# A change to a kernel

A Trainium2 kernel in raw Bass. Each change is traced through the code before it is run; then its result is given, and at the end why.

## The inputs

From the reference program:

~~~python
kernel_name = 'mk_adaln_d1_jaxref_r8_61d2ea'
~~~

The reference program's inputs, by name, type and shape:

~~~text
L0_attn_x: float32 [4, 512, 128]
L0_attn_Wd_q_w: float32 [128, 64]
L0_attn_Wd_q_b: float32 [64]
L0_attn_Wu_q_w: float32 [64, 128]
L0_attn_Wu_q_b: float32 [128]
L0_attn_Wq_r_w: float32 [64, 128]
L0_attn_Wq_r_b: float32 [128]
L0_attn_Wk_r_w: float32 [128, 128]
L0_attn_Wk_r_b: float32 [128]
L0_attn_Wd_kv_w: float32 [128, 64]
L0_attn_Wd_kv_b: float32 [64]
L0_attn_Wu_k_w: float32 [64, 128]
L0_attn_Wu_k_b: float32 [128]
L0_attn_Wu_v_w: float32 [64, 128]
L0_attn_Wu_v_b: float32 [128]
L0_attn_Wo_w: float32 [128, 128]
L0_attn_Wo_b: float32 [128]
L0_ffn_Wg: float32 [128, 8]
L0_ffn_W1: float32 [8, 128, 512]
L0_ffn_b1: float32 [8, 512]
L0_ffn_W2: float32 [8, 512, 128]
L0_ffn_b2: float32 [8, 128]
L0_c: float32 [4, 128]
L0_wmod: float32 [128, 768]
~~~

## The kernel

This version passes the check below. Parts that the changes do not touch are left out, as marked.

~~~python
import numpy as np
import concourse.bass as bass
from concourse import mybir
from contextlib import ExitStack
NB, L, D = 4, 512, 128
NT = NB * L
NH, HD = 16, 8
DC = 64
TC = L // 128
NS = NB * NH // 4
NE, FF, CAP = 8, 512, 2
TOP = NT * CAP // NE
FC = FF // 128
SC = TOP // 128
SCALE = 1.0 / 12.0
EPS = 1e-5
PART_Q = [0, 0, 0, 1, 1, 2]
PART_K = [1, 0, 2, 0, 1, 0]
PR = 8 * len(PART_Q)
HW = D + NE + D
ROUNDS = 15
EXACT = 10
EXP_BANKS = [(4, 5)[n] if n < 2 else (4, 5, 7)[(n + 1) % 3] for n in range(2 * 2 * TC)]
TURN_BANKS, LAST_TURN = (0, 2), 7
CHUNKS, SLOT_BANK = ((0, 2), (2, NE)), (2, 6)
M_GA, M_SB, M_CB, M_GB = range(4)
def build(nc, t, out):
    fp32, bf16, fp16, i32 = mybir.dt.float32, mybir.dt.bfloat16, mybir.dt.float16, mybir.dt.int32
    ACT = mybir.ActivationFunctionType
    ALU = mybir.AluOpType
    AX = mybir.AxisListType
    ds = bass.ds
    qs_dram = nc.dram_tensor("q_parts", [NB, len(PART_Q), 2, HD, 8, L], bf16, kind="Internal").ap()
    ks_dram = nc.dram_tensor("k_parts", [NB, len(PART_Q), 2, HD, 8, L], bf16, kind="Internal").ap()
    rows_dram = nc.dram_tensor("rows", [NT, HW], fp32, kind="Internal").ap()
    ctx = ExitStack()
    with ctx:
        def sb(name, shape, dt=fp32):
            return ctx.enter_context(nc.sbuf_tensor(name, shape, dt))
        def sem(name):
            return ctx.enter_context(nc.semaphore(name))
        X = sb("X", [128, NB * TC, D])
        cT = sb("cT", [D, NB])
        wmod = sb("wmod", [D, 6 * D])
        w_x = sb("w_x", [D, 3 * D])
        w_ct = sb("w_ct", [128, 5 * D])
# ... lines 47 to 53 left out
        wg_wide = sb("wg_wide", [D, 15 + 128])
        ident = sb("ident", [128, 128])
        se = sb("se", [D, 4, NB])
        modcol = sb("modcol", [D, 4, NB])
# ... lines 58 to 66 left out
        MQ, EK, MK, EQ = (sb(n, [128, 2, 2, L], bf16) for n in ("MQ", "EK", "MK", "EQ"))
# ... lines 68 to 71 left out
        PT = big[:, :].rearrange("p (u j c q) -> p u j c q", u=2, j=4, c=TC)
        VA = sb("VA", [128, 2, TC, 4, 32])
# ... lines 74 to 76 left out
        def carve():
            at = [0]
            def view(*shape, dt=fp32):
                n = int(np.prod(shape)) * (4 if dt in (fp32, i32) else 2) // 4
                v = big[:, at[0]:at[0] + n]
                at[0] += n
                assert at[0] <= 2 * 4 * TC * L
                v = v if dt == fp32 else v.bitcast(dt)
                names = "abcd"[:len(shape)]
                return v.rearrange(f"p ({' '.join(names)}) -> p {' '.join(names)}", **dict(zip(names, shape)))
            return view
# ... lines 88 to 93 left out
        def flat(buf, letters):
            axes = " ".join(letters)
            return buf[:].rearrange(f"p {axes} -> p ({axes})")
# ... lines 97 to 108 left out
        NSEG = 128 // NE
        NSEG_ACT = 13
# ... lines 111 to 129 left out
        tok32, warm = sb("tok32", [128, NSEG]), sb("warm", [128, 1])
        ones = sb("ones", [128, 128])
        ps = ctx.enter_context(nc.psum_tensor("ps", [128, 8, 512], fp32))
        l_x = [sem(f"l_x{b}") for b in range(NB)]
# ... lines 134 to 167 left out
        s_next, s_reach, s_found = sem("s_next"), sem("s_reach"), sem("s_found")
        s_one_ab, s_slot, s_idx, s_ones = sem("s_one_ab"), sem("s_slot"), sem("s_idx"), sem("s_ones")
        l_w1 = [sem(f"l_w1_{u}") for u in range(2)]
        l_w2 = [sem(f"l_w2_{u}") for u in range(2)]
# ... lines 172 to 176 left out
        def max_bank(u, n):
            return 2 * ((u + n + (n >= TC)) % 2)
        @block.sync
        def _(sp):
            sp.dma_start(cT[:], t["cT"]).then_inc(l_c, 16)
            sp.dma_start(wmod[:], t["wmod"]).then_inc(l_c, 16)
            sp.dma_start(ident[:], t["ident"]).then_inc(l_id, 16)
            for b in range(NB):
                sp.dma_start(X[:, b * TC:(b + 1) * TC, :],
# ... lines 186 to 199 left out
            def store_parts(b, u):
                for buf, dram, order, done, w in ((kp, ks_dram, PART_K, s_kl, w_k),
                                                  (qp, qs_dram, PART_Q, s_ql, w_q)):
                    sp.wait_ge(done, b + 1)
                    places = dram[b].rearrange("j a d h t -> (a d h) j t")
                    for p in range(3):
                        at = [j for j in range(len(order)) if order[j] == p]
                        step = at[1] - at[0] if len(at) > 1 else 1
                        sp.dma_start(
                            places[:, at[0]:at[-1] + 1:step, :],
                            buf[:, u, p, :].unsqueeze(1).to_broadcast([128, len(at), L])).then_inc(w[u], 16)
            def load_group(s, kbuf, qbuf, slot, done):
                for buf, part in ((kbuf, ks_dram), (qbuf, qs_dram)):
                    for half in range(2):
                        if isinstance(s, int):
                            src = part[s // 4:s // 4 + 1, :, half, :, 2 * (s % 4):2 * (s % 4) + 2, :]
                        else:
                            src = part[ds(s // 4, 1), :, half, :, ds((s % 4) * 2, 2), :]
                        rows = slice(64 * half, 64 * half + PR)
                        sp.dma_start(buf[rows, slot], src.rearrange("o j d i t -> (o j) d (i t)")).then_inc(done, 16)
            def load_max(s, slot):
                sp.wait_ge(s_parts, s + 1)
                for half in range(2):
                    for p in range(3):
                        r = 64 * half + PR + p
                        sp.dma_start(EQ[r:r + 1, slot].rearrange("p i q -> p (i q)"),
                                     mxp[8 * half:8 * half + 8, slot, p, :]).then_inc(l_e[slot], 16)
            def step(s, u, more_max=True, more=True):
                if more_max:
                    sp.wait_ge(s_mx, 8 * (s + 2))
                    load_group(s + 3, MK, MQ, 1 - u, l_m[1 - u])
                if more:
                    if not (isinstance(s, int) and s == 0):
                        sp.wait_ge(s_sc, 16 * s)
                    load_group(s + 1, EK, EQ, 1 - u, l_e[1 - u])
                    load_max(s + 1, 1 - u)
# ... lines 236 to 248 left out
            for u in range(2):
                sp.wait_ge(w_k[u], 16 + 96)
                sp.wait_ge(w_q[u], 16 + 96)
            step(0, 0)
            step(1, 1)
            with sp.Fori(1, NS // 2 - 2) as it:
                step(it * 2, 0)
                step(it * 2 + 1, 1)
            step(12, 0)
            step(13, 1, more_max=False)
            step(14, 0, more_max=False)
            sp.wait_ge(s_gate, 2)
            for b in range(NB):
# ... lines 262 to 271 left out
            def load_expert(e, u):
                if isinstance(e, int):
                    a, b = t["w1"][e], t["w2"][e]
                else:
                    a = t["w1"][ds(e, 1)].rearrange("o h f -> (o h) f")
                    b = t["w2"][ds(e, 1)].rearrange("o f h -> (o f) h")
                    sp.wait_ge(s_up, (e - 1) * FC)
                sp.dma_start(w1s[:, u, :], a).then_inc(l_w1[u], 16)
                if not isinstance(e, int):
                    sp.wait_ge(s_dn, (e - 1) * 2)
                sp.dma_start(w2s[:, u, :, :], b.rearrange("(c p) h -> p c h", p=128)).then_inc(l_w2[u], 16)
# ... lines 283 to 288 left out
        def _(pool):
# ... lines 290 to 302 left out
            nc.gpsimd.memset(VA[:, :, :, :, HD:HD + 1], 1.0).then_inc(s_prep, 1)
            nc.gpsimd.memset(ones[:], 1.0).then_inc(s_ones, 1)
            nc.gpsimd.memset(wg_wide[:], 0.0).then_inc(s_prep, 1)
            pool.wait_ge(s_prep, 3)
# ... lines 307 to 309 left out
            def rotate_q(b):
                pool.wait_ge(s_qt, b + 2)
                nc.gpsimd.tensor_tensor(qad[:], qcs[:], qss[:], ALU.add).then_inc(s_qad, 1)
            def parts_q(b, u, more=True):
                pool.wait_ge(s_qad, b + 2)
                pool.wait_ge(s_u, b + 2)
                nc.gpsimd.tensor_tensor(qf[:], qad[:], qu[:], ALU.add).then_inc(s_qf, 1)
                pool.wait_ge(s_qf, b + 2)
                pool.wait_ge(s_qh, b + 1)
                nc.gpsimd.tensor_tensor(qr[:], qf[:], qp[:, u, 0, :], ALU.subtract).then_inc(s_qr, 1)
                if more:
                    rotate_q(b + 1)
                pool.wait_ge(s_qm, b + 1)
                nc.gpsimd.tensor_tensor(qp[:, u, 2, :], qr[:], qp[:, u, 1, :], ALU.subtract).then_inc(s_ql, 1)
# ... lines 324 to 327 left out
            parts_q(NB - 2, 0)
            parts_q(NB - 1, 1, more=False)
            pool.wait_ge(s_prep, 2)
            def values(s, u):
                if not (isinstance(s, int) and s < 2):
                    pool.wait_ge(s_pv, s - 1)
                pool.sem_inc(s_held, 1)
                src = (Vall[:, s // 4, s % 4] if isinstance(s, int)
                       else Vall[:, ds(s // 4, 1), ds(s % 4, 1)].rearrange("p a b c d -> p (a b c) d"))
                nc.gpsimd.tensor_copy(VA[:, u, :, :, 0:HD],
                                      src.rearrange("p c (j d) -> p c j d", d=HD)).then_inc(s_va, 1)
# ... lines 339 to 368 left out
            def rstd_2(b):
                t4 = slice(b * TC, (b + 1) * TC)
                pool.wait_ge(s_v2, b + 1)
                nc.gpsimd.tensor_tensor(rstd2[:, t4], var2[:, t4], mhalf[:, 0:TC], ALU.pow).then_inc(s_r2, 1)
            def rows_2(b):
                pool.wait_ge(s_xn2, b + 1)
                rows = rw[:, b * TC:(b + 1) * TC, 0:D]
                scale, shift = (modrow[:, b:b + 1, m * D:(m + 1) * D].to_broadcast([128, TC, D]) for m in (M_CB, M_SB))
                nc.gpsimd.tensor_tensor(rows, xn2[:, b % 2], scale, ALU.mult).then_inc(s_xm2, 1)
                pool.wait_ge(s_xm2, b + 1)
                nc.gpsimd.tensor_tensor(rows, rows, shift, ALU.add).then_inc(s_h2, 1)
# ... lines 380 to 389 left out
            def gather(e, tiles=range(SC)):
                if e >= 2 and tiles[0] == 0:
                    pool.wait_ge(s_gg, e - 1)
                for c in tiles:
                    pool.indirect_dma_start(
                        out=ex[:, e % 2, c, :], out_offset=None, in_=rows_dram,
                        in_offset=bass.IndirectOffsetOnAxis(ap=idx[:, e, c:c + 1], axis=0)).then_inc(g_in[e % 2], 16)
            def scatter(e):
                if e > 0:
                    pool.wait_ge(w_sc[(e - 1) % 2], (e - 1) // 2 * 64 + 64)
                for c in range(SC):
                    if c % (SC // 2) == 0:
                        pool.wait_ge(s_yo, 2 * e + c // (SC // 2) + 1)
                    pool.indirect_dma_start(
                        out=out_rows, out_offset=bass.IndirectOffsetOnAxis(ap=idx[:, e, c:c + 1], axis=0),
                        in_=ys[:, e % 2, c, :], in_offset=None, compute_op=ALU.add).then_inc(w_sc[e % 2], 16)
# ... lines 406 to 422 left out
        def _(act):
            act.wait_ge(l_c, 32)
            nc.scalar.activation(se[:, 0, :], cT[:], ACT.Exp, scale=-1.0).then_inc(s_silu, 1)
            def modrow_out(b):
                act.wait_ge(s_mod, b + 2)
                nc.scalar.activation(modrow[:, b, :], ps[:, 2 + b % 2, :], ACT.Copy).then_inc(s_modr, 1)
# ... lines 429 to 431 left out
            def h_out(b):
                act.wait_ge(s_T, b + 1)
                nc.scalar.activation(hT[:, b, :], ps[:, 6 + b % 2, :], ACT.Identity,
                                     bias=modcol[:, 0, b:b + 1], scale=modcol[:, 1, b:b + 1]).then_inc(s_hT, 1)
            def ct_out(b):
                act.wait_ge(s_CT, b + 1)
                nc.scalar.activation(ct[:, b, :], ps[:, b % 2, :], ACT.Identity, bias=bcol[:, 0:1]).then_inc(s_ct, 1)
# ... lines 439 to 462 left out
            def max_out(s):
                act.wait_ge(s_mt, s + 1)
                if not (isinstance(s, int) and s == 0):
                    act.wait_ge(s_parts, s)
                nc.scalar.activation(mxn[:], ps[0:16, 7, 0:128], ACT.Copy).then_inc(s_mn, 1)
            def out_copy(s):
                act.wait_ge(s_pv, s + 1)
                if not (isinstance(s, int) and s == 0):
                    act.wait_ge(s_ot, s)
                nc.scalar.activation(osb[:], ps[:, 6, :], ACT.Copy).then_inc(s_oe, 1)
            def gates_out(b):
                act.wait_ge(s_gl, b + 1)
                cols = slice(b * TC * NE, (b + 1) * TC * NE)
                nc.scalar.activation(ge[:, cols], ps[:, 1, cols], ACT.Exp, scale=-1.0).then_inc(s_ge, 1)
            def step(s, u, prev=True, more_max=True, last=False, banks=EXP_BANKS):
                for n in range(16):
                    if n == 0 and prev:
                        out_copy(s - 2)
                    if n == 2 and more_max:
                        max_out(s + 1)
                    if n == 9 and last:
                        out_copy(14)
                    if n in (7, 13) and last:
                        gates_out(n // 8)
                    i, kc, half = n // 8, (n // 2) % 4, n % 2
                    if n == 0 and not (isinstance(s, int) and s < 2):
                        act.wait_ge(s_pv, s - 1)
                    act.wait_ge(s_sc, 16 * s + n + 1)
                    nc.scalar.activation(PT[:, u, 2 * i + half, kc, :], ps[:, banks[n], :], ACT.Exp,
                                         scale=SCALE).then_inc(s_ex, 1)
            max_out(0)
            max_out(1)
            step(0, 0, prev=False, more_max=False)
            step(1, 1, prev=False)
            with act.Fori(1, NS // 2 - 1) as it:
                step(it * 2, 0)
                step(it * 2 + 1, 1)
            step(14, 0, banks=(4, 5) * 8)
            step(15, 1, more_max=False, last=True, banks=(4, 5) * 8)
            out_copy(15)
            gates_out(2)
# ... lines 504 to 507 left out
            nc.scalar.activation(tok32[:], tok16[:], ACT.Copy).then_inc(s_tok, 1)
            act.wait_ge(s_ones, 1)
            nc.scalar.activation(warm[:], ones[:, 0:1], ACT.Gelu)
            for n, (first, last) in enumerate(CHUNKS):
                if n == 1:
# ... lines 513 to 522 left out
            def gelu(e, u):
                if not (isinstance(e, int) and e < 2):
                    act.wait_ge(s_dn, (e - 1) * 2)
                for f in range(FC):
                    act.wait_ge(s_up, e * FC + f + 1)
                    bias = b1c[:, e, f:f + 1] if isinstance(e, int) else b1c[:, ds(e, 1), f]
                    nc.scalar.activation(hid[:, u, f, :], ps[:, 1 + f, :], ACT.Gelu, bias=bias).then_inc(s_gelu, 1)
# ... lines 530 to 535 left out
        def _(dve):
# ... lines 537 to 542 left out
            def moments(b):
                t4 = slice(b * TC, (b + 1) * TC)
                dve.wait_ge(l_x[b], 16)
                for n in range(b * TC, (b + 1) * TC):
                    ins = nc.vector.bn_stats(stat[:, n, :], X[:, n, :])
                ins.then_inc(s_stat, 1)
                dve.wait_ge(s_stat, 2 * b + 1)
                for n in range(b * TC, (b + 1) * TC):
                    ins = nc.vector.bn_aggr(mv[:, n, :], stat[:, n, :])
                ins.then_inc(s_stat, 1)
                dve.wait_ge(s_stat, 2 * b + 2)
                nc.vector.tensor_scalar_add(var[:, t4], mv[:, t4, 1], EPS).then_inc(s_ln, 1)
            def norm(b):
                dve.wait_ge(s_rstd, b + 1)
                for n in range(b * TC, (b + 1) * TC):
                    ins = nc.vector.tensor_scalar(xn[:, n, :], X[:, n, :], mv[:, n, 0:1], rstd[:, n:n + 1],
                                                  ALU.subtract, ALU.mult)
                ins.then_inc(s_xn, 1)
# ... lines 561 to 588 left out
            def values_out(b):
                dve.wait_ge(s_V, b + 1)
                nc.vector.tensor_tensor(
                    Vall[:, b], ps[:, 4 + b % 2, :].rearrange("p (c g d) -> p g c d", c=TC, g=4),
                    bv_row[:].rearrange("p (g d) -> p g d", g=4).unsqueeze(2).to_broadcast([128, 4, TC, 32]),
                    ALU.add).then_inc(s_vd, 1)
# ... lines 595 to 600 left out
            def rotate_k(b):
                dve.wait_ge(s_kAB, b + 1)
                nc.vector.scalar_tensor_tensor(out=kcs[:], in0=ps[:, 2, :], scalar=bcol[:, 5:6], in1=cos_t[:],
                                               op0=ALU.add, op1=ALU.mult)
                nc.vector.scalar_tensor_tensor(out=kss[:], in0=ps[:, 3, :], scalar=bcol[:, 6:7], in1=sin_t[:],
                                               op0=ALU.add, op1=ALU.mult).then_inc(s_kt, 1)
            def parts_k(b, u, more=True):
                dve.wait_ge(s_kt, b + 2)
                nc.vector.tensor_tensor(kad[:], kcs[:], kss[:], ALU.add).then_inc(s_kad, 1)
# ... lines 610 to 630 left out
            def normed(s, bank):
                dve.wait_ge(s_ot, s + 1)
                o = ps[:, bank, :].rearrange("p (a d) -> p a d", d=32)
                nc.vector.reciprocal(rs[:].unsqueeze(2), o[:, :, HD:HD + 1]).then_inc(s_rs, 1)
                dve.wait_ge(s_rs, s + 1)
                dst = (An[:, s // 4, :, s % 4, :] if isinstance(s, int) else
                       An[:, ds(s // 4, 1), :, ds(s % 4, 1), :].rearrange("p a q g c -> p (a q g) c"))
                nc.vector.tensor_tensor(
                    dst.rearrange("p q (j d) -> p q j d", d=HD),
                    o.rearrange("p (q j) d -> p q j d", j=4)[:, :, :, 0:HD],
                    rs[:].rearrange("p (q j) -> p q j", j=4).unsqueeze(3).to_broadcast([128, TC, 4, HD]),
                    ALU.mult).then_inc(s_no, 1)
            def maxima(s, u, n):
                if n == 0 and not (isinstance(s, int) and s < 2):
                    dve.wait_ge(s_mt, s - 1)
                dve.wait_ge(s_mx, 8 * s + n + 1)
                nc.vector.tensor_reduce(mx[:, u, :].rearrange("p (h a) -> p h a", h=2)[:, :, n],
                                        ps[:, max_bank(u, n):max_bank(u, n) + 2, :], AX.X, ALU.max,
                                        negate=True).then_inc(s_mxd, 1)
            def step(s, u, prev=True, more_max=True):
                for n in range(8):
                    if n == TC and prev:
                        normed(s - 2, TURN_BANKS[u])
                    if more_max:
                        maxima(s + 2, u, n)
# ... lines 656 to 671 left out
            def normed_2(b):
                dve.wait_ge(s_r2, b + 1)
                if b >= 2:
                    dve.wait_ge(s_xm2, b - 1)
                    dve.wait_ge(s_h2t, b - 1)
                for c in range(TC):
                    n = b * TC + c
                    ins = nc.vector.tensor_scalar(xn2[:, b % 2, c, :], x2[:, n, :], mv2[:, n, 0:1], rstd2[:, n:n + 1],
                                                  ALU.subtract, ALU.mult)
                ins.then_inc(s_xn2, 1)
            def a_out(b):
                dve.wait_ge(s_aT, b + 1)
                if b >= 2:
                    dve.wait_ge(s_y, b - 1)
                nc.vector.tensor_copy(aT[:, b % 2, :], ps[:, 0, :]).then_inc(s_aTe, 1)
            def h2_out(b):
                dve.wait_ge(s_h2t, b + 1)
                if b >= 2:
                    dve.wait_ge(s_gl, b - 1)
                nc.vector.tensor_scalar(h2T[:, b % 2, :], ps[:, 2, :], modcol[:, 3, b:b + 1], modcol[:, 2, b:b + 1],
                                        ALU.mult, ALU.add).then_inc(s_h2e, 1)
            def gates_in(b):
                cols = slice(b * TC * NE, (b + 1) * TC * NE)
                dve.wait_ge(s_ge, b + 1)
                nc.vector.tensor_scalar_add(ge[:, cols], ge[:, cols], 1.0).then_inc(s_g1, 1)
                dve.wait_ge(s_g1, b + 1)
                nc.vector.reciprocal(rw[:, b * TC:(b + 1) * TC, D:D + NE],
                                     ge[:, cols].rearrange("p (n e) -> p n e", e=NE)).then_inc(s_g, 1)
# ... lines 700 to 703 left out
            parts_k(NB - 2, 0)
            parts_k(NB - 1, 1, more=False)
            for n in range(3, 8):
                maxima(0, 0, n)
            for n in range(8):
                maxima(1, 1, n)
            step(0, 0, prev=False)
            step(1, 1, prev=False)
            with dve.Fori(1, NS // 2 - 1) as it:
                step(it * 2, 0)
                step(it * 2 + 1, 1)
            dve.wait_ge(s_xb, 1)
            a_out(0)
# ... lines 717 to 742 left out
            def counts(now):
                for j in range(3):
                    ins = nc.vector.tensor_scalar(ge3[:, j, :], sv, now[:, j:j + 1].bitcast(fp32), None, ALU.is_ge,
                                                  ALU.add, accum_out=cnt3[:, j:j + 1])
                ins.then_inc(s_cnt, 1)
            def reach(k):
                dve.wait_ge(s_tot, k + 1)
                nc.vector.tensor_scalar(reach3, ps[:, 0, 0:3], float(TOP), None, ALU.is_ge, ALU.add,
                                        accum_out=reached).then_inc(s_reach, 1)
                dve.wait_ge(s_reach, k + 1)
# ... lines 753 to 779 left out
            def link(ins):
                step_[0] += 1
                ins.then_inc(s_tk, 1)
                dve.wait_ge(s_tk, step_[0])
            link(nc.vector.tensor_scalar(gt, sv, base.bitcast(fp32), None, ALU.is_gt, ALU.add, accum_out=cnt_gt))
            link(nc.vector.tensor_scalar(eq, sv, base.bitcast(fp32), None, ALU.is_equal))
            dve.wait_ge(s_ones, 1)
            nc.vector.tensor_tensor_scan(ep, ones[:], eq, 0.0, ALU.mult, ALU.add).then_inc(s_sel, 1)
            dve.wait_ge(s_selp, 1)
            link(nc.vector.tensor_scalar(lim1, ps[:, 0, 0:1], -1.0, float(TOP), ALU.mult, ALU.add))
            link(nc.vector.tensor_tensor(lim, lim1, ps[:, 0, 1:2], ALU.subtract))
            link(nc.vector.scalar_tensor_tensor(out=junk, in0=ep, scalar=lim, in1=eq, op0=ALU.is_le, op1=ALU.mult))
            link(nc.vector.tensor_tensor(sel, junk, gt, ALU.add))
            nc.vector.tensor_tensor_scan(pp, ones[:], sel, 0.0, ALU.mult, ALU.add).then_inc(s_sel, 1)
            dve.wait_ge(s_selp, 2)
            nc.vector.scalar_tensor_tensor(out=junk, in0=pp, scalar=ps[:, 0, 2:3], in1=sel, op0=ALU.add,
# ... lines 796 to 802 left out
            def rows_up(e, u):
                dve.wait_ge(s_gt, e + 1)
                nc.vector.tensor_copy(exT[:, u, :], ps[:, 0, :]).then_inc(s_gx, 1)
            def factors(e, u):
                if not (isinstance(e, int) and e < 2):
                    dve.wait_ge(s_yo, (e - 1) * 2)
                g = ex[:, u, :, D + e:D + e + 1] if isinstance(e, int) else ex[:, u, :, ds(e + D, 1)]
                nc.vector.tensor_tensor(gg[:, u], ex[:, u, :, D + NE:HW], g.to_broadcast([128, SC, D]),
                                        ALU.mult).then_inc(s_gg, 1)
# ... lines 812 to 826 left out
                    rest = a_n.rearrange("p (e s) a -> p e s a", s=NSEG)[:, :, NSEG_ACT:NSEG, :]
                    nc.vector.tensor_tensor(rest, rest, tok16[:, NSEG_ACT:NSEG].unsqueeze(1).unsqueeze(3).to_broadcast(
                        [128, last - first, NSEG - NSEG_ACT, 16]), ALU.mult)
                nc.vector.tensor_tensor(one_b[:, t16, :], posb_h[:, t16].unsqueeze(2).to_broadcast([128, width, 32]),
                                        iota32[:].unsqueeze(1).to_broadcast([128, width, 32]),
                                        ALU.is_equal).then_inc(s_one_ab, 1)
                if n == 1:
                    rows_up(0, 0)
                dve.wait_ge(s_slot, 3 * n + 3)
                for w in range(4):
                    nc.vector.tensor_copy(
                        idx[32 * w:32 * w + 32, first:last, :],
                        ps[0:32, SLOT_BANK[n] + 1, first * 16:last * 16].rearrange(
                            "p (e c w) -> p e c w", c=4, w=4)[:, :, :, w]).then_inc(s_idx, 1)
            def gated(e, u):
                b2v = b2r[:, e:e + 1, :] if isinstance(e, int) else b2r[:, ds(e, 1), :]
                for h in range(2):
                    tiles = slice(h * SC // 2, (h + 1) * SC // 2)
                    dve.wait_ge(s_dn, e * 2 + h + 1)
                    nc.vector.tensor_tensor(yb[:, u, tiles], ps[:, 5 + h, 0:TOP // 2].rearrange("p (c d) -> p c d", d=D),
                                            b2v.to_broadcast([128, SC // 2, D]), ALU.add).then_inc(s_yb, 1)
                    if h == 0:
                        dve.wait_ge(s_gg, e + 1)
                        if not (isinstance(e, int) and e < 2):
                            dve.wait_ge(w_sc[u], (e // 2) * 64)
                    dve.wait_ge(s_yb, e * 2 + h + 1)
                    nc.vector.tensor_tensor(ys[:, u, tiles], yb[:, u, tiles], gg[:, u, tiles],
                                            ALU.mult).then_inc(s_yo, 1)
            factors(0, 0)
            rows_up(1, 1)
            factors(1, 1)
            gated(0, 0)
            with dve.Fori(0, NE // 2 - 1) as it:
                for u in (1, 0):
                    e = it * 2 + 2 - u
                    rows_up(e + 1, 1 - u)
                    factors(e + 1, 1 - u)
                    gated(e, u)
            gated(NE - 1, 1)
        @block.tensor
        def _(pe):
            mm = nc.tensor.matmul
            pe.wait_ge(s_silu, 4)
            for j, m in enumerate((0, 1, 3, 4)):
                ins = mm(ps[:, 4, j * NB:(j + 1) * NB], wmod[:, m * D:(m + 1) * D], se[:, 3, :], start=True, stop=True)
            ins.then_inc(s_mod, 1)
            def modrows(b):
                if b >= 2:
                    pe.wait_ge(s_modr, b - 1)
                mm(ps[:, 2 + b % 2, :], se[:, 3, b:b + 1].to_broadcast([D, 128]), wmod[:, 2 * D:6 * D],
                   start=True, stop=True).then_inc(s_mod, 1)
            modrows(0)
            modrows(1)
            pe.wait_ge(l_id, 16)
            pe.wait_ge(s_modc, 2)
            for n in range(NB + 2):
                if n < NB:
                    b = n
                    pe.wait_ge(s_xn, b + 1)
                    if b >= 2:
                        pe.wait_ge(s_hT, b - 1)
                    for c in range(TC):
                        ins = nc.tensor.transpose(ps[:, 6 + b % 2, c * 128:(c + 1) * 128], xn[:, b * TC + c, :],
                                                  ident[:])
                    ins.then_inc(s_T, 1)
                if 1 <= n <= NB:
                    b = n - 1
                    pe.wait_ge(s_hT, b + 1)
                    if b == 0:
                        pe.wait_ge(l_w, 48)
                    if b >= 2:
                        pe.wait_ge(s_ct, b - 1)
                    mm(ps[:, b % 2, :], w_x[:, 0:D], hT[:, b, :], start=True, stop=True).then_inc(s_CT, 1)
                if n >= 2:
                    b = n - 2
                    pe.wait_ge(s_ct, b + 1)
                    if b >= 2:
                        pe.wait_ge(s_vd, b - 1)
                    for c in range(TC):
                        ins = mm(ps[:, 4 + b % 2, c * 128:(c + 1) * 128], ct[64:128, b, c * 128:(c + 1) * 128],
                                 w_ct[64:128, 4 * D:5 * D], start=True, stop=True)
                    ins.then_inc(s_V, 1)
                if 2 <= n < NB:
                    modrows(n)
            pe.wait_ge(s_modr, NB)
            with pe.Fori(0, NB) as b:
                h_b = hT[:, ds(b, 1), :].rearrange("p o t -> p (o t)")
                c_b = ct[:, ds(b, 1), :].rearrange("p o t -> p (o t)")
                pe.wait_ge(s_kt, b + 1)
                mm(ps[:, 2, :], w_x[:, D:2 * D], h_b, start=True, stop=True)
                mm(ps[:, 3, :], w_x[:, 2 * D:3 * D], h_b, start=True, stop=True).then_inc(s_kAB, 1)
                pe.wait_ge(s_vd, NB)
                pe.wait_ge(s_kf, b + 1)
                mm(ps[:, 5, :], w_ct[:, 3 * D:4 * D], c_b, start=True, stop=True).then_inc(s_kc, 1)
                pe.wait_ge(s_qt, b + 1)
                mm(ps[:, 6, :], w_ct[:, D:2 * D], c_b, start=True, stop=True)
                mm(ps[:, 7, :], w_ct[:, 2 * D:3 * D], c_b, start=True, stop=True).then_inc(s_qAB, 1)
                pe.wait_ge(s_u, b + 1)
                mm(ps[:, 4, :], w_ct[:, 0:D], c_b, start=True, stop=True).then_inc(s_qc, 1)
            def max_unit(s, u, n):
                i, qc = n // 4, n % 4
                if n == 0:
                    pe.wait_ge(l_m[u], (s // 2 + 1) * 64)
                if n == TC + 1:
                    if not (isinstance(s, int) and s < 4):
                        pe.wait_ge(s_no, s - 3)
                elif not (isinstance(s, int) and 8 * s + n < 2):
                    pe.wait_ge(s_mxd, 8 * s + n - (n != TC))
                for half in range(2):
                    rows = slice(64 * half, 64 * half + PR)
                    ins = mm(ps[:, max_bank(u, n) + half, :], MQ[rows, u, i, qc * 128:(qc + 1) * 128],
                             MK[rows, u, i, :], start=True, stop=True)
                ins.then_inc(s_mx, 1)
            def max_turn(s, u):
                pe.wait_ge(s_mxd, 8 * s + 8)
                if not (isinstance(s, int) and s == 0):
                    pe.wait_ge(s_mn, s)
                nc.tensor.transpose(ps[0:16, 7, 0:128], mx[:, u, :], ident[:]).then_inc(s_mt, 1)
            def exp_unit(s, u, n, banks=EXP_BANKS):
                i, kc, half = n // 8, (n // 2) % 4, n % 2
                if n == 0:
                    pe.wait_ge(l_e[u], (s // 2 + 1) * 160)
                if banks is EXP_BANKS and n == 4:
                    pe.wait_ge(s_mn, s + 2)
                elif banks is EXP_BANKS and n > 4:
                    pe.wait_ge(s_ex, 16 * s + n - 2)
                elif not (isinstance(s, int) and 16 * s + n < 2):
                    pe.wait_ge(s_ex, 16 * s + n - 1)
                rows = slice(64 * half, 64 * half + PR + 3)
                mm(ps[:, banks[n], :], EK[rows, u, i, kc * 128:(kc + 1) * 128], EQ[rows, u, i, :],
                   start=True, stop=True).then_inc(s_sc, 1)
            def weigh(s, u, kc, cols=slice(0, L)):
                if cols.start:
                    pass
                else:
                    pe.wait_ge(s_ex, 16 * s + 2 * kc + 10)
                if kc == 0 and not cols.start:
                    pe.wait_ge(s_va, s + 1)
                    if not (isinstance(s, int) and s == 0):
                        pe.wait_ge(s_oe, s)
                for j in range(4):
                    ins = mm(ps[32 * j:32 * j + 32, 6, cols], VA[:, u, kc, j, :], PT[:, u, j, kc, cols],
                             start=kc == 0 and not cols.start, stop=kc == TC - 1 and cols.stop == L)
                if kc == TC - 1 and cols.stop == L:
                    ins.then_inc(s_pv, 1)
            def out_turn(s, bank):
                pe.wait_ge(s_oe, s + 1)
                if bank == LAST_TURN:
                    pe.wait_ge(s_mn, NS)
                    pe.wait_ge(s_no, s)
                else:
                    pe.wait_ge(s_mxd, 8 * s + 8 * 4 + TC - 1)
                for c in range(TC):
                    ins = nc.tensor.transpose(ps[:, bank, c * 128:(c + 1) * 128], osb[:, c * 128:(c + 1) * 128], ident[:])
                ins.then_inc(s_ot, 1)
            def turn_a(b):
                pe.wait_ge(s_no, 4 * b + 4)
                if b >= 1:
                    pe.wait_ge(s_aTe, b)
                for c in range(TC):
                    ins = nc.tensor.transpose(ps[:, 0, c * 128:(c + 1) * 128],
                                              An[:, b, c].rearrange("p g d -> p (g d)"), ident[:])
                ins.then_inc(s_aT, 1)
            def project(b):
                pe.wait_ge(s_aTe, b + 1)
                if b >= 1:
                    pe.wait_ge(s_x2, b)
                if b == NB - 1:
                    pe.wait_ge(s_ge, b)
                for c in range(TC):
                    ins = mm(ps[:, 1, c * 128:(c + 1) * 128], aT[:, b % 2, c * 128:(c + 1) * 128],
                             wo_g[:, b, :], start=True, stop=True)
                ins.then_inc(s_y, 1)
            def turn_h(b):
                pe.wait_ge(s_xn2, b + 1)
                if b >= 1:
                    pe.wait_ge(s_h2e, b)
                for c in range(TC):
                    ins = nc.tensor.transpose(ps[:, 2, c * 128:(c + 1) * 128], xn2[:, b % 2, c, :], ident[:])
                ins.then_inc(s_h2t, 1)
            def route_top(b):
                pe.wait_ge(s_h2e, b + 1)
                for c in range(TC):
                    n = b * TC + c
                    ins = mm(ps[:, 3, 0:128], wg_wide[:, 15 - n:143 - n], h2T[:, b % 2, c * 128:(c + 1) * 128],
                             start=n == 0, stop=n == NB * TC - 1)
                if b == NB - 1:
                    ins.then_inc(s_lg, 1)
            def route_gates(b):
                pe.wait_ge(s_x2, max(b, NB - 2) + 1)
                if b >= 1:
                    pe.wait_ge(s_ge, b)
                for c in range(TC):
                    n = b * TC + c
                    ins = mm(ps[:, 1, n * NE:(n + 1) * NE], h2T[:, b % 2, c * 128:(c + 1) * 128], wg[:],
                             start=True, stop=True)
                ins.then_inc(s_gl, 1)
            def keep_warm(n):
                for _ in range(n):
                    mm(ps[:, 4, :], ident[:], wmod[:, 0:512], start=True, stop=True)
            def beside_14(n):
                for at, stage, b in ((0, turn_a, 0), (1, project, 0), (2, turn_a, 1), (4, project, 1),
                                     (5, turn_a, 2), (7, project, 2)):
                    if n == at:
                        stage(b)
            def step(s, u, prev=True, prev2=True, more_max=True, turn=True, beside=None, banks=EXP_BANKS):
                for n in range(8):
                    if n == 1 and turn:
                        max_turn(s + 1, 1 - u)
                    if n == 4 and prev2:
                        out_turn(s - 2, TURN_BANKS[u] if more_max else LAST_TURN)
                    if more_max:
                        max_unit(s + 2, u, n)
                    exp_unit(s, u, 2 * n, banks)
                    exp_unit(s, u, 2 * n + 1, banks)
                    if prev:
                        weigh(s - 1, 1 - u, n // 2, slice(n % 2 * (L // 2), (n % 2 + 1) * (L // 2)))
                    if beside is not None:
                        beside(n)
            pe.wait_ge(s_kt, NB + 1)
            for n in range(8):
                max_unit(0, 0, n)
            for done in (s_kf, s_u, s_qt):
                pe.wait_ge(done, NB + 1)
            max_turn(0, 0)
            for n in range(8):
                max_unit(1, 1, n)
            max_turn(1, 1)
            step(0, 0, prev=False, prev2=False, turn=False)
            step(1, 1, prev2=False)
            with pe.Fori(1, NS // 2 - 1) as it:
                step(it * 2, 0)
                step(it * 2 + 1, 1)
            pe.wait_ge(s_mxd, 8 * NS)
            pe.wait_ge(s_gate, 2)
            pe.wait_ge(s_prep, 4)
            step(14, 0, more_max=False, beside=beside_14, banks=(4, 5) * 8)
            for n in range(8):
                if n == 4:
                    out_turn(13, LAST_TURN)
                exp_unit(15, 1, 2 * n, (4, 5) * 8)
                exp_unit(15, 1, 2 * n + 1, (4, 5) * 8)
                if n < TC:
                    weigh(14, 0, n)
                elif n > TC:
                    weigh(15, 1, n - TC - 1)
                if n in (0, 3, 7):
                    turn_h(n // 3)
                elif n in (2, 5):
                    route_top(n // 3)
                    route_gates(n // 3)
                elif n == 6:
                    out_turn(14, LAST_TURN)
            weigh(15, 1, TC - 1)
            route_top(2)
            out_turn(15, LAST_TURN)
            route_gates(2)
            turn_a(3)
            project(3)
            keep_warm(1)
            turn_h(3)
            route_top(3)
            route_gates(3)
            pe.wait_ge(l_top, 16 * 8)
            with pe.Fori(0, ROUNDS // 5) as it:
                for v in range(5):
                    pe.wait_ge(s_cnt, it * 5 + v + 1)
                    mm(ps[:, 0, 0:3], same_e[:], cnt3, start=True, stop=True).then_inc(s_tot, 1)
            pe.wait_ge(s_sel, 1)
            mm(ps[:, 0, 0:1], same_e[:], cnt_gt, start=True, stop=True)
            mm(ps[:, 0, 1:2], lower[:], ep[:, 127:128], start=True, stop=True).then_inc(s_selp, 1)
            pe.wait_ge(s_sel, 2)
            mm(ps[:, 0, 2:3], lower[:], pp[:, 127:128], start=True, stop=True).then_inc(s_selp, 1)
            pe.wait_ge(s_sel, 3)
            pe.wait_ge(s_ge, NB)
            nc.tensor.transpose(ps[:, 1, 0:128], junk, ident[:]).then_inc(s_selp, 1)
            def turn(e, u):
                pe.wait_ge(g_in[u], (e // 2 + 1) * 64)
                if not (isinstance(e, int) and e == 0):
                    pe.wait_ge(s_gx, e)
                for c in range(SC):
                    ins = nc.tensor.transpose(ps[:, 0, c * 128:(c + 1) * 128], ex[:, u, c, 0:D], ident[:])
                ins.then_inc(s_gt, 1)
            def up(e, u, chunks):
                if 0 in chunks:
                    pe.wait_ge(s_gx, e + 1)
                    pe.wait_ge(l_w1[u], (e // 2 + 1) * 16)
                for f in chunks:
                    if not (isinstance(e, int) and e == 0):
                        pe.wait_ge(s_gelu, (e - 1) * FC + f + 1)
                    mm(ps[:, 1 + f, :], w1s[:, u, f * 128:(f + 1) * 128], exT[:, u, :],
                       start=True, stop=True).then_inc(s_up, 1)
            TURN_AT = 5
            for n, (first, last) in enumerate(CHUNKS):
                if n == 1:
                    keep_warm(4)
                pe.wait_ge(s_one_ab, n + 1)
                if n == 1:
                    pe.wait_ge(s_one_t, 1)
                for e in range(first, last):
                    if n == 1 and e == TURN_AT:
                        turn(0, 0)
                    for s in range(NSEG):
                        ins = mm(ps[0:16, SLOT_BANK[n], 32 * e:32 * e + 32], one_a[:, e * NSEG + s, :],
                                 one_b[:, e * NSEG + s, :], start=s == 0, stop=s == NSEG - 1)
                ins.then_inc(s_slot, 1)
                pe.wait_ge(s_slot, 3 * n + 2)
                for e in range(first, last):
                    ins = nc.tensor.transpose(ps[0:32, SLOT_BANK[n] + 1, 16 * e:16 * e + 16],
                                              slots[0:16, 32 * e:32 * e + 32], ident[0:16, 0:16])
                ins.then_inc(s_slot, 1)
            def down(e, u):
                pe.wait_ge(s_gelu, e * FC + FC)
                pe.wait_ge(l_w2[u], (e // 2 + 1) * 16)
                for c in range(SC):
                    h, at = c // (SC // 2), c % (SC // 2)
                    if at == 0 and not (isinstance(e, int) and e == 0):
                        pe.wait_ge(s_yb, e * 2 + h - 1)
                    for f in range(FC):
                        ins = mm(ps[:, 5 + h, at * 128:(at + 1) * 128], hid[:, u, f, c * 128:(c + 1) * 128],
                                 w2s[:, u, f, :], start=f == 0, stop=f == FC - 1)
                    if at == SC // 2 - 1:
                        ins.then_inc(s_dn, 1)
            def expert(e, u):
                up(e, u, range(1, FC - 1))
                turn(e + 1, 1 - u)
                up(e, u, range(FC - 1, FC))
                up(e + 1, 1 - u, range(1))
                down(e, u)
            up(0, 0, range(FC))
            turn(1, 1)
            up(1, 1, range(1))
            pe.wait_ge(s_idx, 8)
            down(0, 0)
            with pe.Fori(0, NE // 2 - 1) as it:
                expert(it * 2 + 1, 1)
                expert(it * 2 + 2, 0)
            up(NE - 1, 1, range(1, FC))
            down(NE - 1, 1)
def tables():
    ids = np.arange(D // 2, dtype=np.float32)
    theta = (np.float32(10000.0) ** (np.float32(-2.0) * ids) / np.float32(D // 2)).astype(np.float32)
    r = np.arange(L, dtype=np.float32)[None, :] * theta[:, None]
    cos, sin = np.repeat(np.cos(r), 2, 0), np.repeat(np.sin(r), 2, 0)
    sin[0::2] *= -1.0
    return cos.astype(np.float32), sin.astype(np.float32)
def kernel(**inputs):
    import concourse.bacc as bacc
    from concourse.bass_utils import run_bass_kernel_spmd as run
    a = {k.replace("L0_attn_", "").replace("L0_ffn_", "").replace("L0_", ""): np.asarray(v) for k, v in inputs.items()}
    order = np.array([(8 * half + h8) * HD + d for half in range(2) for d in range(HD) for h8 in range(8)])
    swapped = order ^ 1
    vorder = np.array([(8 * half + 2 * g + i) * HD + d
                       for g in range(4) for i in range(2) for half in range(2) for d in range(HD)])
    none = np.zeros((DC, D), np.float32)
    cos, sin = tables()
    part = np.arange(128)
    seg = part // (128 // NE)
    arrays = {
        "x": a["x"],
        "cT": a["c"].T,
        "wmod": a["wmod"],
        "w_x": np.concatenate([a["Wd_q_w"], a["Wd_kv_w"], a["Wk_r_w"][:, order], a["Wk_r_w"][:, swapped]], 1),
        "w_ct": np.concatenate([
            np.concatenate([a["Wu_q_w"][:, order], a["Wq_r_w"][:, order], a["Wq_r_w"][:, swapped], none, none], 1),
            np.concatenate([none, none, none, a["Wu_k_w"][:, order], a["Wu_v_w"][:, vorder]], 1)], 0),
        "bcol": np.stack([np.concatenate([a["Wd_q_b"], a["Wd_kv_b"]]), a["Wu_q_b"][order], a["Wq_r_b"][order],
                          a["Wq_r_b"][swapped], a["Wu_k_b"][order], a["Wk_r_b"][order], a["Wk_r_b"][swapped]], 1),
        "brow": np.stack([a["Wu_v_b"][vorder], a["Wo_b"]]),
        "cos": cos[order], "sin": sin[order],
        "wo": a["Wo_w"][vorder, :],
        "wg": a["Wg"],
        "ident": np.eye(128, dtype=np.float32),
        "w1": a["W1"], "w2": a["W2"], "b2": a["b2"],
        "b1c": a["b1"].reshape(NE, FC, 128).transpose(2, 0, 1),
        "same_e": (seg[:, None] == seg[None, :]).astype(np.float16),
        "lower": ((seg[:, None] == seg[None, :]) & (part[:, None] < part[None, :])).astype(np.float32),
        "scale_t": np.tile(2.0 ** (2 * np.arange(ROUNDS - 1, -1, -1)), (128, 1)).astype(np.float32),
        "cand_t": np.tile(np.append(np.array([1, 2, 3, 0]) * 4 ** np.arange(ROUNDS - 1, -1, -1)[:, None], [[0] * 4], 0),
                          (128, 1, 1)).astype(np.int32),
        "iota32": np.tile(np.arange(32), (128, 1)).astype(np.float16),
        "tok16": (np.arange(128 // NE)[None, :] * 128 + part[:, None]).astype(np.float16),
    }
    arrays = {k: np.ascontiguousarray(v) for k, v in arrays.items()}
    nc = bacc.Bacc("TRN2", target_bir_lowering=False, num_devices=1)
    t = {k: nc.dram_tensor("in_" + k, list(v.shape), mybir.dt.from_np(v.dtype), kind="ExternalInput").ap()
         for k, v in arrays.items()}
    out = nc.dram_tensor("out", [NB, L, D], mybir.dt.float32, kind="ExternalOutput").ap()
    build(nc, t, out)
    r = run(nc, [{"in_" + k: v for k, v in arrays.items()}], core_ids=[0])
    return r.results[0]["out"]
~~~

## The check

Each version is built for the chip and then run in the instruction-level simulator with its race detector on. The run must end, and the outputs must be finite and agree with the reference within bounds. A version can fail by a data race, a semaphore race, a deadlock, NaN or inf, wrong values, a read of memory that it has not written, or a refusal by the build. The simulator fills memory that was never written with NaN and refuses most reads of bytes that still belong to an earlier tile.

## Change 1, to the kernel above

~~~diff
--- before.py
+++ after.py
@@ -1024,6 +1024,11 @@
             def keep_warm(n):
                 for _ in range(n):
                     mm(ps[:, 4, :], ident[:], wmod[:, 0:512], start=True, stop=True)
+            warm_w = ident[:].bitcast(bf16)[:, 0:128]
+            warm_x = wmod[:].bitcast(bf16)[:, 0:512]
+            def stay_warm(n):
+                for _ in range(n):
+                    mm(ps[:, 6, :], warm_w, warm_x, start=True, stop=True)
             def beside_14(n):
                 for at, stage, b in ((0, turn_a, 0), (1, project, 0), (2, turn_a, 1), (4, project, 1),
                                      (5, turn_a, 2), (7, project, 2)):
@@ -1038,9 +1043,9 @@
                     if more_max:
                         max_unit(s + 2, u, n)
                     exp_unit(s, u, 2 * n, banks)
-                    exp_unit(s, u, 2 * n + 1, banks)
                     if prev:
                         weigh(s - 1, 1 - u, n // 2, slice(n % 2 * (L // 2), (n % 2 + 1) * (L // 2)))
+                    exp_unit(s, u, 2 * n + 1, banks)
                     if beside is not None:
                         beside(n)
             pe.wait_ge(s_kt, NB + 1)
@@ -1051,8 +1056,9 @@
             max_turn(0, 0)
             for n in range(8):
                 max_unit(1, 1, n)
+                stay_warm(3)
             max_turn(1, 1)
-            step(0, 0, prev=False, prev2=False, turn=False)
+            step(0, 0, prev=False, prev2=False, turn=False, beside=lambda n: stay_warm(2))
             step(1, 1, prev2=False)
             with pe.Fori(1, NS // 2 - 1) as it:
                 step(it * 2, 0)
~~~

### Trace

1. The hunks, in order.
   - Hunk 1 defines `warm_w = ident[:].bitcast(bf16)[:, 0:128]`, `warm_x = wmod[:].bitcast(bf16)[:, 0:512]` and `stay_warm(n)`, which writes PSUM bank 6 with no waits and no increments.
   - Hunk 2 moves `exp_unit(s, u, 2n + 1)` behind the `weigh` call in `step`. It touches banks 4, 5, 7 and 6, and `s_sc`, `s_ex`, `s_va`, `s_oe`, `s_pv`.
   - Hunk 3 adds `stay_warm(3)` after each of 8 `max_unit(1, 1, n)` calls, and `stay_warm(2)` as `beside` in step 0. That makes 24 + 16 matmuls.

2. Shapes. `ident` is [128, 128] fp32, so its bf16 view is [128, 256], cut to 128 columns. `wmod` is [128, 768] fp32, so its view is [128, 1536], cut to 512. Both operands are bf16, in SBUF and at offset 0. The output is 512 fp32, exactly one bank. `bitcast` on a view is already used in `carve`. Nothing is illegal here.

3. Are the bytes loaded? PE has passed `pe.wait_ge(l_id, 16)` for `ident`. It has passed `s_silu >= 4`, which stands behind the scalar engine's `l_c >= 32`. The printed loads on `l_c` are `cT` and `wmod`. PE has already read `wmod` in `modrows`. The memory is written.

4. Does another engine still use bank 6? Its last earlier writer is `mm(ps[:, 6, :], w_ct[:, D:2 * D], c_b)` in the `Fori`, which guards its reuse with `s_qt >= b + 1`. The prologue waits for `(s_kf, s_u, s_qt)` at NB + 1 before `max_turn(0, 0)`, and every `stay_warm` comes later. The next reader is `out_copy(0)`, which waits for `s_pv >= 1`. That increment comes from `weigh(0, 0, 3, ...)` in step 1. No reader overlaps the new writes.

5. Do the new writes spoil accumulation? In step 1, n = 0, `weigh(0, 0, 0, slice(0, 256))` has start true for each j. The Trainium skill's PSUM page says a first matmul clears the written bits over the whole bank in the written quadrants. The four j cover all four quadrants. At n = 1, columns 256 to 511 come with start false, find clear bits and overwrite. At n = 2, kc = 1 adds to fresh sums. Whatever `stay_warm` left is replaced in every column.

6. Does the moved `exp_unit` break a count? Step 1, n = 0: `exp_unit(1, 1, 0)` waits for `s_ex >= 15`, and `weigh(0, 0, 0)` waits for 10, `s_va >= 1`, and no `s_oe`. Step 2, n = 0: `weigh(1, ...)` needs `s_ex >= 26`, `s_va >= 2`, `s_oe >= 1`. `out_copy(0)` sits before exponential 0 of scalar step 2 and needs only `s_pv >= 1`, so it does not need the delayed unit 1. At n = 6, kc = 3 needs `s_ex >= 32`, already passed by the earlier units. Step 14, n = 0 needs `s_oe >= 13`. `out_copy(12)` needs `s_pv >= 13` and `s_ot >= 12`, both from PE step 13. No cycle forms.

7. Banks and buffers after the move. The order among exp units is unchanged: unit 4 in bank 7 keeps `s_mn >= s + 2`, and unit 5 in bank 4 waits for `s_ex >= 16s + 3`, which covers unit 2. `max_turn` at n = 1 still follows units 0 and 1. `weigh(s - 1)` reads `PT[:, 1 - u]`, while the scalar engine's step s writes `PT[:, u]` after `s_pv >= s - 1`. At n = 7, `s_pv` is raised before unit 15 is issued, and step s + 1 then writes the other half only after that. The pool's `values` uses the same `s_pv` bound. The waits hold.

8. What values does `stay_warm` compute? `bitcast` reinterprets and does not convert. For `ident`, 1.0 is 0x3F800000: its low half reads 0 and its high half reads bf16 1.0. So `warm_w` is finite, with a one at column 2p + 1 for p < 64. For `wmod`, even columns are the low 16 mantissa bits of ordinary fp32 weights. Bits 14 to 7 of that half are a bf16 exponent. All ones, meaning inf or NaN, comes up about once in 256. The slice holds 128 × 256 = 32,768 such halves, about 128 of them non-finite if the weights are randomly drawn full-precision fp32.

9. Do these reach PSUM? Each output sums all 128 rows, and 0 × inf or 0 × NaN is NaN. One bad entry in a column makes that column NaN across the output partitions. Roughly 100 even columns of bank 6 become NaN at the first `stay_warm`, before `max_unit(1, 1, 1)`. By step 5 the values never reach the output. A check of intermediate results still meets them. Existing `keep_warm` uses fp32 `ident` and `wmod` and yields finite numbers, so this hazard is new. The draw of `wmod` is not printed; weights of zero, or weights already rounded to bf16, would avoid it.

10. Weighing. Ordering, banks, accumulation bits and counts all close. The one fault is non-finite data on the way, from the raw low halves of `wmod`, met at the first `stay_warm`. If only the output were checked, step 5's start flag would hide it. The check names NaN or inf as a failure, so the forecast is a stop on a non-finite matmul, with real doubt about how strictly a discarded result is examined.

Verdict before the run: it produces NaN or inf (chance of passing: 39 in 100).

### Result

The version produced NaN or inf.

~~~text
NonfiniteError: wmod has 112 nan elements, 0.1708984375%
~~~

## Trying a fix

Step 8 found this: `warm_x` exposes the low halves of `wmod`. The message counts 112 nan elements; 112 of 128 × 512 = 65,536 is 0.1708984375%. The check stops at the operand, before step 9's sums. Reading only the high halves keeps the bf16 width and all 512 columns.

~~~diff
--- before.py
+++ after.py
@@ -1026,5 +1026,5 @@
                     mm(ps[:, 4, :], ident[:], wmod[:, 0:512], start=True, stop=True)
             warm_w = ident[:].bitcast(bf16)[:, 0:128]
-            warm_x = wmod[:].bitcast(bf16)[:, 0:512]
+            warm_x = wmod[:].bitcast(bf16)[:, 1:1024:2]
             def stay_warm(n):
                 for _ in range(n):
~~~

Each odd bf16 column keeps the sign, full exponent and top mantissa bits of a finite fp32 weight, so it cannot be inf or NaN. `1:1024:2` gives 512 columns within 1536. The new risk is the stride of two in the moving operand, starting 2 bytes in, which is element-aligned. Bank 6 and the moved `exp_unit` keep their waits, as steps 4 to 7 hold. A pass is likely. Chance of passing: 88 in 100.

The patched version passed the check.

The run confirms that the high halves are finite and that the stride of two is accepted; the patched version was not run on a chip. The patch cures the fault and gives up only the contiguous moving read. The fp32 operands of `keep_warm` would also be finite (not run). The patch leaves every wait as it was, but the forecast's "as steps 4 to 7 hold" is too broad: step 7 has one false clause, named below. The pass does not test each hunk alone.

## Why change 1 failed

The rule that decides the case comes from the message: a non-finite operand is refused even if its product is discarded. Before the change, `keep_warm` read the same weights as fp32, where they are finite.

On a chip, by the PSUM page, `weigh(0, ...)` with `start` true clears the bits of bank 6 in all four quadrants. The next writes then overwrite, so the NaNs would not reach the output (not run). Only the checker objects.

The trace in hindsight. The forecast was right, and step 8 decided it.

Step 9 has "A check of intermediate results still meets them", but the message names the operand `wmod`, and not the results in bank 6. The doubt in step 10 over a discarded result is thereby settled, and so is the doubt about the draw: the weights are not all zero or bf16-rounded.

Step 7 has "`s_pv` is raised before unit 15 is issued". The increment rides on the last `weigh` matmul and fires at its completion, while unit 15 waits for no `s_pv`; only queue order is given. Nothing rests on that clause: the scalar engine's step s + 1 waits for `s_pv` at s itself before it writes the other half of `PT`.

Step 4 leaned on left-out readers of bank 6 behind `s_qt`.

To carry over. When a dummy matmul gets its operands by bitcasting fp32 data to bf16, check the low halves as bf16 values: arbitrary weights can give NaN or inf, while constants such as 1.0 stay finite. The operand check applies even if the product is thrown away.
